# A change to a kernel

A Trainium2 kernel in raw Bass. Each change is traced through the code before it is run; then its result is given, and at the end why.

## The inputs

From the reference program:

~~~python
kernel_name = 'mk_cond_resid_d1_seqx_r2_cf21ce'
_drawn_inputs = setup_inputs
def setup_inputs(seed: int=0):
    np.random.seed(seed)
    _w = jnp.asarray
    def _rec_inputs():
        import jax
        import jax.numpy as jnp
        _rk = jax.random.key(seed)
        x = -0.0003929 + 0.9999 * jax.random.normal(jax.random.fold_in(_rk, 1), (32, 512, 512), jnp.float32)
        _lenS = 512 - jax.random.randint(jax.random.fold_in(_rk, 7), (32,), 0, max(1, 512 // 4) + 1, jnp.int32)
        _lenS2 = 512 - jax.random.randint(jax.random.fold_in(_rk, 8), (32,), 0, max(1, 512 // 4) + 1, jnp.int32)
        fside_Bx1x1024x16_0 = 0.00222621 + 0.99962 * jax.random.normal(jax.random.fold_in(_rk, 11), (32, 1, 512, 16), jnp.float32)
        cond_1024 = -0.00745576 + 0.997402 * jax.random.normal(jax.random.fold_in(_rk, 12), (32, 512), jnp.float32)
        return (x, fside_Bx1x1024x16_0, cond_1024)
    x, fside_Bx1x1024x16_0, cond_1024 = _rec_inputs()
    def _L0_cond_setup():
        import jax, jax.numpy as jnp
        import numpy as np
        B, F_, IN, OUT, R = (32, 256, 512, 512, 16)
        key = jax.random.key(seed)
        ks = jax.random.split(key, 6)
        x = jax.random.normal(ks[0], (B, F_, IN), dtype=jnp.float32)
        u = jax.random.normal(ks[1], (B, 1, OUT, R), dtype=jnp.float32)
        v = jax.random.normal(ks[2], (B, 1, IN, R), dtype=jnp.float32)
        b = jax.random.normal(ks[3], (B, 1, OUT), dtype=jnp.float32)
        lim = 1.0 / np.sqrt(IN)
        W = jax.random.uniform(ks[4], (OUT, IN), minval=-lim, maxval=lim, dtype=jnp.float32)
        fc_bias = jax.random.uniform(ks[5], (OUT,), minval=-lim, maxval=lim, dtype=jnp.float32)
        return {'x': x, 'u': u, 'v': v, 'b': b, 'W': W, 'fc_bias': fc_bias}
    _L0_cond_all = _L0_cond_setup()
    _L0_cond_in = {k: v for k, v in _L0_cond_all.items() if k in ('W', 'fc_bias')}
    del _L0_cond_all
    return {'x': x, 'fside_Bx1x1024x16_0': fside_Bx1x1024x16_0, 'cond_1024': cond_1024, 'L0_cond_W': _L0_cond_in['W'], 'L0_cond_fc_bias': _L0_cond_in['fc_bias']}
def setup_inputs(seed=0):
    import zlib
    import numpy as np
    out = dict(_drawn_inputs(seed))
    spreads = {}
    factors = {'fside_Bx1x1024x16_0': 8.0, 'L0_cond_fc_bias': 3.98}
    for name, (base, spread) in spreads.items():
        noise = np.random.default_rng([zlib.crc32(name.encode()), seed]).standard_normal(out[name].shape)
        drawn = base * np.exp(spread * noise) if base else spread * noise
        out[name] = jnp.asarray(drawn.astype(out[name].dtype))
    for name, factor in factors.items():
        out[name] = (out[name] * factor).astype(out[name].dtype)
    return out
~~~

## The kernel

This version passes the check below.

~~~python
from contextlib import ExitStack
import concourse.bass as bass
from concourse import mybir
P = 128
UNROLL = 4
def cond_residual_kernel(nc, x_t, w_t, factors, cond, fc_bias, out_t):
    fp32 = mybir.dt.float32
    fp32r = mybir.dt.float32r
    ALU = mybir.AluOpType
    ACT = mybir.ActivationFunctionType
    BATCHES, FEATURES, ROWS = x_t.shape
    CHUNKS = FEATURES // P
    GROUPS = BATCHES // UNROLL
    RANK = factors.shape[0] // UNROLL
    UPDATE_SCALE = 1.0 / (FEATURES * RANK)
    X_SLOTS = UNROLL
    SLOTS = 2
    TILES = 2
    TILE = P // TILES
    STACK_DMAS = 5 * TILES
    HALF = CHUNKS // 2
    PIECEWISE = 2
    WARM_UPS = 5
    PHASES = ((0, 1), (2, 3), (1, 0), (3, 2))
    ctx = ExitStack()
    with ctx:
        def sb(name, shape, dt):
            return ctx.enter_context(nc.sbuf_tensor(name, shape, dt))
        def ps(name, shape, dt):
            return ctx.enter_context(nc.psum_tensor(name, shape, dt))
        def sem(name):
            return ctx.enter_context(nc.semaphore(name))
        base_w = sb("base_w", [P, CHUNKS, FEATURES], fp32)
        full_w = sb("full_w", [P, CHUNKS, FEATURES], fp32)
        w_high = [sb(f"w_high{s}", [P, CHUNKS, FEATURES], fp32r) for s in range(SLOTS)]
        w_low = [sb(f"w_low{s}", [P, CHUNKS, FEATURES], fp32r) for s in range(SLOTS)]
        x_in = [sb(f"x_in{s}", [P, CHUNKS, ROWS], fp32) for s in range(X_SLOTS)]
        x_high = [sb(f"x_high{s}", [P, CHUNKS, ROWS], fp32r) for s in range(SLOTS)]
        x_low = [sb(f"x_low{s}", [P, CHUNKS, ROWS], fp32r) for s in range(SLOTS)]
        result = [sb(f"result{s}", [P, CHUNKS, ROWS], fp32) for s in range(SLOTS)]
        f_first = sb("f_first", [RANK, FEATURES], fp32)
        f_parts = sb("f_parts", [UNROLL * RANK, GROUPS, 3, FEATURES], fp32)
        f_stack = [sb(f"f_stack{s}", [P, 2, FEATURES], fp32r) for s in range(SLOTS)]
        cond_sb = sb("cond_sb", [P, BATCHES, CHUNKS], fp32)
        fc_sb = sb("fc_sb", [P, CHUNKS], fp32)
        bias = sb("bias", [P, BATCHES * CHUNKS], fp32)
        idle = sb("idle", [P, ROWS], mybir.dt.bfloat16)
        idle_gelu = sb("idle_gelu", [P, 1], fp32)
        update = ps("update", [P, CHUNKS, FEATURES], fp32)
        y = [ps(f"y{m}", [P, ROWS], fp32) for m in range(CHUNKS)]
        f_first_loaded = sem("f_first_loaded")
        f_loaded = [sem("f_loaded_group0"), sem("f_loaded_rest")]
        bias_loaded = sem("bias_loaded")
        w_loaded = [sem(f"w_loaded{c}") for c in range(CHUNKS)]
        x_first_loaded = [sem(f"x_first_loaded{c}") for c in range(CHUNKS)]
        x_loaded = [sem(f"x_loaded{s}") for s in range(X_SLOTS)]
        f_high_ready = sem("f_high_ready")
        f_low_ready = sem("f_low_ready")
        stacked = [sem(f"stacked{s}") for s in range(SLOTS)]
        bias_ready = sem("bias_ready")
        idle_zeroed = sem("idle_zeroed")
        update_ready = sem("update_ready")
        full_w_ready = sem("full_w_ready")
        w_high_ready = sem("w_high_ready")
        w_low_ready = sem("w_low_ready")
        x_high_ready = sem("x_high_ready")
        x_low_ready = sem("x_low_ready")
        half_summed = sem("half_summed")
        y_ready = sem("y_ready")
        gelu_ready = sem("gelu_ready")
        result_ready = sem("result_ready")
        stored = [sem(f"stored{s}") for s in range(SLOTS)]
        def made(b):
            if isinstance(b, int) and b < PIECEWISE:
                return CHUNKS * (b + 1)
            return CHUNKS * PIECEWISE + b - (PIECEWISE - 1)
        def piecewise(t, j):
            return isinstance(t, int) and UNROLL * t + j < PIECEWISE
        def batch_chunks(dram, b, chunks):
            return dram[bass.ds(b, 1)].rearrange("a (p c) f -> p (a c) f", c=CHUNKS)[:, chunks, :]
        def groups(engine, step):
            for j in range(UNROLL):
                step(0, j)
            with engine.Fori(1, GROUPS - 1) as t:
                for j in range(UNROLL):
                    step(t, j)
            for j in range(UNROLL):
                step(GROUPS - 1, j)
        def is_first(t, j):
            return isinstance(t, int) and t == 0 and j == 0
        def is_last(t, j):
            return isinstance(t, int) and t == GROUPS - 1 and j == UNROLL - 1
        def is_whole(t, j):
            return piecewise(t, j) or is_last(t, j)
        def half_rows(half):
            return slice(half * TILE, (half + 1) * TILE)
        def next_batch(t, j):
            return t + (j + 1) // UNROLL, (j + 1) % UNROLL
        def previous_batch(t, j):
            return (t, j - 1) if j else (t - 1, UNROLL - 1)
        block = ctx.enter_context(nc.Block())
        @block.sync
        def _(sp):
            def load_x(t, j):
                sp.dma_start(x_in[j][:, :, :],
                             batch_chunks(x_t, UNROLL * t + j, slice(0, CHUNKS))).then_inc(x_loaded[j], 16)
            def stack_factors(t, j):
                parts = f_parts[j * RANK:(j + 1) * RANK, bass.ds(t, 1), :, :].rearrange("r a h i -> r (a h) i")
                slot = j % SLOTS
                high, low = parts[:, 0:1, :], parts[:, 1:2, :]
                for copy in range(TILES):
                    row = copy * TILE
                    for g, sides, pair in ((0, slice(0, 2), high.to_broadcast([RANK, 2, FEATURES])),
                                           (1, slice(0, 2), parts[:, 0:2, :]),
                                           (2, slice(0, 1), low), (2, slice(1, 2), high),
                                           (3, slice(0, 2), low.to_broadcast([RANK, 2, FEATURES]))):
                        sp.dma_start(f_stack[slot][row + g * RANK:row + (g + 1) * RANK, sides, :].bitcast(fp32),
                                     pair).then_inc(stacked[slot], 16)
            sp.dma_start(f_first[:, :], factors[0:RANK, 0, :]).then_inc(f_first_loaded, 16)
            for c in range(CHUNKS):
                sp.dma_start(base_w[:, c, :], w_t[:, c, :]).then_inc(w_loaded[c], 16)
            load_x(0, 1)
            sp.dma_start(cond_sb[:, :, :], cond).then_inc(bias_loaded, 16)
            sp.dma_start(fc_sb[:, :], fc_bias).then_inc(bias_loaded, 16)
            sp.wait_ge(f_low_ready, 1)
            stack_factors(0, 1)
            stack_factors(0, 2)
            sp.dma_start(f_parts[:, 1:GROUPS, 2, :], factors[:, 1:GROUPS, :]).then_inc(f_loaded[1], 16)
            for j in range(2, X_SLOTS):
                load_x(0, j)
            def step(t, j):
                b = UNROLL * t + j
                last_group = isinstance(t, int) and t == GROUPS - 1
                if not (last_group and j >= UNROLL - 3):
                    t3, j3 = t + (j + 3) // UNROLL, (j + 3) % UNROLL
                    sp.wait_ge(update_ready, made(b + 1))
                    stack_factors(t3, j3)
                parts = [slice(0, HALF), slice(HALF, CHUNKS)]
                if is_last(t, j):
                    parts[1:] = [slice(m, m + 1) for m in range(HALF, CHUNKS)]
                for n, part in enumerate(parts):
                    sp.wait_ge(result_ready, 2 * b + n + 1)
                    sp.dma_start(batch_chunks(out_t, b, part),
                                 result[j % SLOTS][:, part, :]).then_inc(stored[j % SLOTS], 16)
                if j == 0 and not last_group:
                    sp.wait_ge(f_low_ready, t + 2)
                if not last_group:
                    load_x(t + 1, j)
            groups(sp, step)
            sp.wait_ge(stored[0], 2 * 16 * BATCHES // SLOTS)
            sp.wait_ge(stored[1], 2 * 16 * BATCHES // SLOTS + 16 * (HALF - 1))
        @block.scalar
        def _(act):
            def split_factors(t):
                act.wait_ge(f_loaded[0 if isinstance(t, int) and t == 0 else 1], 16)
                nc.scalar.activation(f_parts[:, bass.ds(t, 1), 0, :].bitcast(fp32r),
                                     f_parts[:, bass.ds(t, 1), 2, :], ACT.Copy).then_inc(f_high_ready, 1)
            def split_x(t, j):
                act.wait_ge(x_loaded[j], 16 * (t + 1) if j else 16 * t)
                b = UNROLL * t + j
                if not (isinstance(t, int) and b < SLOTS):
                    act.wait_ge(y_ready, CHUNKS * (b - 1))
                nc.scalar.activation(x_high[j % SLOTS][:, :, :], x_in[j][:, :, :],
                                     ACT.Copy).then_inc(x_high_ready, 1)
            def split_w(t, j):
                act.wait_ge(full_w_ready, made(UNROLL * t + j))
                nc.scalar.activation(w_high[j % SLOTS][:, :, :], full_w[:, :, :],
                                     ACT.Copy).then_inc(w_high_ready, 1)
            def high_pieces(b, c):
                if b == 0:
                    act.wait_ge(x_first_loaded[c], 16)
                else:
                    act.wait_ge(x_loaded[b], 16)
                nc.scalar.activation(x_high[b][:, c, :], x_in[b][:, c, :], ACT.Copy).then_inc(x_high_ready, 1)
                act.wait_ge(full_w_ready, CHUNKS * b + c + 1)
                nc.scalar.activation(w_high[b][:, c, :], full_w[:, c, :], ACT.Copy).then_inc(w_high_ready, 1)
            def gelu(t, j, m):
                b = UNROLL * t + j
                act.wait_ge(y_ready, CHUNKS * b + (m if is_whole(t, j) else m // TILES * TILES + 1) + 1)
                if m == 0 and not (isinstance(t, int) and b < SLOTS):
                    act.wait_ge(stored[j % SLOTS], 2 * 16 * (UNROLL // SLOTS * t + j // SLOTS))
                if m == 0 and is_first(t, j):
                    act.wait_ge(bias_ready, 1)
                nc.scalar.activation(result[j % SLOTS][:, m, :], y[m][:, :], ACT.Gelu,
                                     bias=bias[:, bass.ds(b * CHUNKS + m, 1)]).then_inc(gelu_ready, 1)
            for c in range(CHUNKS):
                act.dma_start(x_in[0][:, c, :],
                              x_t[0].rearrange("(p c) f -> p c f", c=CHUNKS)[:, c, :]).then_inc(x_first_loaded[c], 16)
                if c == 0:
                    act.dma_start(f_parts[:, 0, 2, :], factors[:, 0, :]).then_inc(f_loaded[0], 16)
            act.wait_ge(idle_zeroed, 1)
            nc.scalar.activation(idle_gelu[:, :], idle[:, 0:1], ACT.Gelu)
            for c in range(CHUNKS):
                high_pieces(0, c)
                if c == 0:
                    split_factors(0)
            def step(t, j):
                b = UNROLL * t + j
                last_group = isinstance(t, int) and t == GROUPS - 1
                tn, jn = next_batch(t, j)
                tp, jp = previous_batch(t, j)
                if not is_first(t, j) and not is_whole(tp, jp):
                    for m in range(TILES, CHUNKS):
                        gelu(tp, jp, m)
                if piecewise(tn, jn):
                    for c in range(CHUNKS // 2):
                        high_pieces(b + 1, c)
                elif not is_last(t, j):
                    split_x(tn, jn)
                    split_w(tn, jn)
                for m in range(CHUNKS if is_whole(t, j) else TILES):
                    gelu(t, j, m)
                if piecewise(tn, jn):
                    for c in range(CHUNKS // 2, CHUNKS):
                        high_pieces(b + 1, c)
                if j == 0 and not last_group:
                    split_factors(t + 1)
            groups(act, step)
        @block.vector
        def _(dve):
            def low_part(out, whole, high, ready):
                nc.vector.tensor_tensor(out, whole, high.bitcast(fp32), ALU.subtract).then_inc(ready, 1)
            def full_weights(chunks):
                nc.vector.scalar_tensor_tensor(full_w[:, chunks, :], update[:, chunks, :], UPDATE_SCALE,
                                               base_w[:, chunks, :], ALU.mult, ALU.add).then_inc(full_w_ready, 1)
            def low_factors(t):
                dve.wait_ge(f_high_ready, t + 1)
                low_part(f_parts[:, bass.ds(t, 1), 1, :].bitcast(fp32r), f_parts[:, bass.ds(t, 1), 2, :],
                         f_parts[:, bass.ds(t, 1), 0, :], f_low_ready)
            def pieces(b, c):
                n, one = CHUNKS * b + c + 1, slice(c, c + 1)
                dve.wait_ge(update_ready, n)
                if b == 0:
                    dve.wait_ge(w_loaded[c], 16)
                else:
                    dve.wait_ge(w_high_ready, n - CHUNKS)
                    dve.wait_ge(w_low_ready, n - CHUNKS)
                full_weights(one)
                dve.wait_ge(x_high_ready, n)
                low_part(x_low[b][:, one, :], x_in[b][:, one, :], x_high[b][:, one, :], x_low_ready)
                dve.wait_ge(w_high_ready, n)
                low_part(w_low[b][:, one, :], full_w[:, one, :], w_high[b][:, one, :], w_low_ready)
            for c in range(CHUNKS):
                pieces(0, c)
                if c == 0:
                    low_factors(0)
            dve.wait_ge(bias_loaded, 2 * 16)
            nc.vector.tensor_tensor(bias[:, :].rearrange("p (b m) -> p b m", m=CHUNKS), cond_sb[:, :, :],
                                    fc_sb[:, :].rearrange("p (a m) -> p a m", a=1)
                                    .to_broadcast([P, BATCHES, CHUNKS]), ALU.add).then_inc(bias_ready, 1)
            def add_x(t, j, chunks):
                dve.wait_ge(gelu_ready, CHUNKS * (UNROLL * t + j) + chunks.stop)
                part = result[j % SLOTS][:, chunks, :]
                nc.vector.tensor_tensor(part, part, x_in[j][:, chunks, :], ALU.add).then_inc(result_ready, 1)
            def finish_previous(t, j):
                if not is_first(t, j):
                    add_x(*previous_batch(t, j), slice(HALF, CHUNKS))
                if j == 1 and not (isinstance(t, int) and t == GROUPS - 1):
                    low_factors(t + 1)
            def step(t, j):
                b = UNROLL * t + j
                tn, jn = next_batch(t, j)
                slot = jn % SLOTS
                if piecewise(tn, jn):
                    for c in range(CHUNKS):
                        pieces(b + 1, c)
                elif not is_last(t, j):
                    dve.wait_ge(update_ready, made(b + 1))
                    dve.wait_ge(w_high_ready, made(b))
                    dve.wait_ge(w_low_ready, made(b))
                    full_weights(slice(0, CHUNKS))
                if not piecewise(t, j):
                    finish_previous(t, j)
                if not is_last(t, j) and not piecewise(tn, jn):
                    dve.wait_ge(x_high_ready, made(b + 1))
                    low_part(x_low[slot][:, :, :], x_in[jn][:, :, :], x_high[slot][:, :, :], x_low_ready)
                    dve.wait_ge(w_high_ready, made(b + 1))
                    low_part(w_low[slot][:, :, :], full_w[:, :, :], w_high[slot][:, :, :], w_low_ready)
                if piecewise(t, j):
                    finish_previous(t, j)
                add_x(t, j, slice(0, HALF))
            groups(dve, step)
            for m in range(HALF, CHUNKS):
                add_x(GROUPS - 1, UNROLL - 1, slice(m, m + 1))
        @block.gpsimd
        def _(pool):
            nc.gpsimd.memset(idle[:, :], 0.0).then_inc(idle_zeroed, 1)
        @block.tensor
        def _(pe):
            def high_high(slot, m, c):
                nc.tensor.matmul(y[m][:, :], w_high[slot][:, c, m * P:(m + 1) * P], x_high[slot][:, c, :],
                                 start=(c == 0), stop=False)
            def high_low(slot, m, c):
                nc.tensor.matmul(y[m][:, :], w_high[slot][:, c, m * P:(m + 1) * P], x_low[slot][:, c, :],
                                 start=False, stop=False)
            def low_high(slot, m, c):
                mm = nc.tensor.matmul(y[m][:, :], w_low[slot][:, c, m * P:(m + 1) * P], x_high[slot][:, c, :],
                                      start=False, stop=(c == CHUNKS - 1))
                if c == CHUNKS - 1:
                    mm.then_inc(y_ready, 1)
            def half_product(w, x, half, m, c, first, last):
                rows = half_rows(half)
                return nc.tensor.matmul(y[m][:, :], w[rows, c, m * P:(m + 1) * P], x[rows, c, :],
                                        start=first, stop=last)
            def halves(b, slot, phase):
                tiles = PHASES[phase]
                opens = phase < CHUNKS // TILES
                if opens:
                    pe.wait_ge(gelu_ready, CHUNKS * (b - 1) + max(tiles) + 1)
                else:
                    pe.wait_ge(half_summed, CHUNKS * (b - PIECEWISE) + max(tiles) + 1)
                for c in range(CHUNKS):
                    for half, m in enumerate(tiles):
                        half_product(w_high[slot], x_high[slot], half, m, c, opens and c == 0, False)
                    for half, m in enumerate(tiles):
                        half_product(w_high[slot], x_low[slot], half, m, c, False, False)
                if phase == 0:
                    pe.wait_ge(w_low_ready, made(b))
                for c in range(CHUNKS):
                    for half, m in enumerate(tiles):
                        mm = half_product(w_low[slot], x_high[slot], half, m, c, False,
                                          not opens and c == CHUNKS - 1)
                        if c == CHUNKS - 1:
                            mm.then_inc(half_summed if opens else y_ready, 1)
            def piece(b, c):
                n = CHUNKS * b + c + 1
                if c == CHUNKS - 1:
                    pe.wait_ge(x_low_ready, n)
                    pe.wait_ge(w_low_ready, n)
                    for m in range(CHUNKS):
                        high_high(b, m, c)
                        high_low(b, m, c)
                        low_high(b, m, c)
                    return
                pe.wait_ge(x_high_ready, n)
                pe.wait_ge(w_high_ready, n)
                for m in range(CHUNKS):
                    if b > 0 and c == 0:
                        pe.wait_ge(gelu_ready, CHUNKS * (b - 1) + m + 1)
                    high_high(b, m, c)
                pe.wait_ge(x_low_ready, n)
                for m in range(CHUNKS):
                    high_low(b, m, c)
                pe.wait_ge(w_low_ready, n)
                for m in range(CHUNKS):
                    low_high(b, m, c)
            def first_update(c):
                nc.tensor.matmul(update[:, c, :], f_first[:, c * P:(c + 1) * P], f_first[:, :],
                                 start=True, stop=True).then_inc(update_ready, 1)
            def rank_update(t, j):
                slot = j % SLOTS
                b = UNROLL * t + j
                uses = UNROLL // SLOTS * t + (j // SLOTS + 1 if slot else j // SLOTS)
                pe.wait_ge(stacked[slot], 16 * STACK_DMAS * uses)
                pe.wait_ge(full_w_ready, made(b - 1))
                for c in range(CHUNKS):
                    rows = half_rows(c % TILES)
                    mm = nc.tensor.matmul(update[:, c, :], f_stack[slot][rows, 0, c * P:(c + 1) * P],
                                          f_stack[slot][rows, 1, :], start=True, stop=True)
                    if piecewise(t, j) or c == CHUNKS - 1:
                        mm.then_inc(update_ready, 1)
            pe.wait_ge(idle_zeroed, 1)
            for _ in range(WARM_UPS):
                nc.tensor.matmul(y[0][:, :], idle[:, 0:P], idle[:, :], start=True, stop=True)
            pe.wait_ge(f_first_loaded, 16)
            for c in range(CHUNKS - 1):
                first_update(c)
            for c in range(CHUNKS):
                if c == 1:
                    first_update(CHUNKS - 1)
                if c == CHUNKS // 2:
                    rank_update(0, 1)
                piece(0, c)
            def step(t, j):
                b = UNROLL * t + j
                slot = j % SLOTS
                if is_first(t, j):
                    return
                if piecewise(t, j):
                    for c in range(CHUNKS):
                        if c == CHUNKS // 2:
                            rank_update(*next_batch(t, j))
                        piece(b, c)
                    return
                if not is_last(t, j):
                    rank_update(*next_batch(t, j))
                pe.wait_ge(w_high_ready, made(b))
                pe.wait_ge(x_low_ready, made(b))
                if not is_last(t, j):
                    for phase in range(CHUNKS):
                        halves(b, slot, phase)
                    return
                for m in range(CHUNKS):
                    pe.wait_ge(gelu_ready, CHUNKS * (b - 1) + m + 1)
                    for c in range(CHUNKS):
                        high_high(slot, m, c)
                        high_low(slot, m, c)
                    if m == 0:
                        pe.wait_ge(w_low_ready, made(b))
                    for c in range(CHUNKS):
                        low_high(slot, m, c)
            groups(pe, step)
def kernel(x, fside_Bx1x1024x16_0, cond_1024, L0_cond_W, L0_cond_fc_bias):
    import numpy as np
    import concourse.bacc as bacc
    from concourse import mybir as _mybir
    from concourse.bass_utils import run_bass_kernel_spmd
    x = np.asarray(x)
    batches, rows, features = x.shape
    chunks = features // P
    rank = fside_Bx1x1024x16_0.shape[-1]
    x_t = np.ascontiguousarray(x.transpose(0, 2, 1))
    w_t = np.ascontiguousarray(np.asarray(L0_cond_W).reshape(P, chunks, P, chunks).transpose(2, 3, 1, 0)
                               .reshape(P, chunks, features))
    factors = np.asarray(fside_Bx1x1024x16_0).reshape(batches // UNROLL, UNROLL, P, chunks, rank)
    factors = np.ascontiguousarray(factors.transpose(1, 4, 0, 3, 2).reshape(UNROLL * rank, batches // UNROLL, features))
    cond = np.ascontiguousarray(np.asarray(cond_1024).reshape(batches, P, chunks).transpose(1, 0, 2))
    fc_bias = np.ascontiguousarray(np.asarray(L0_cond_fc_bias).reshape(P, chunks))
    nc = bacc.Bacc("TRN2", target_bir_lowering=False, num_devices=1)
    arrays = {"x_t": x_t, "w_t": w_t, "factors": factors, "cond": cond, "fc_bias": fc_bias}
    args = [nc.dram_tensor(name, a.shape, _mybir.dt.from_np(a.dtype), kind="ExternalInput").ap()
            for name, a in arrays.items()]
    out_t = nc.dram_tensor("out_t", x_t.shape, _mybir.dt.float32, kind="ExternalOutput").ap()
    cond_residual_kernel(nc, *args, out_t)
    got = run_bass_kernel_spmd(nc, [arrays], core_ids=[0])
    return np.ascontiguousarray(got.results[0]["out_t"].transpose(0, 2, 1))
~~~

## The check

Each version is built for the chip and then run in the instruction-level simulator with its race detector on. The run must end, and the outputs must be finite and agree with the reference within bounds. A version can fail by a data race, a semaphore race, a deadlock, NaN or inf, wrong values, a read of memory that it has not written, or a refusal by the build. The simulator fills memory that was never written with NaN and refuses most reads of bytes that still belong to an earlier tile. The race detector takes semaphore waits and drains, with what follows from them, as order. Queue order serves between TensorE's matmuls and transposes, except in the row-tile case below; on another engine it does not order a compute instruction's write after an earlier compute instruction's read, whatever the distance. It also counts as data races, when nothing orders them, two engines on one PSUM bank and 32-partition quadrant, reads included; two matmuls from different row tiles of one tiling mode into one bank and quadrant; and two Pool instructions in which different Q7 cores both read or both write the same 16 partitions, the cores being counted from each operand's start partition. A wait on an engine's compute instruction covers its earlier compute instructions. Most reads of SBUF or PSUM bytes last written under another tensor's name are refused, padding included.

## Change 1, to the kernel above

~~~diff
--- before.py
+++ after.py
@@ -3,21 +3,23 @@
 from concourse import mybir
 P = 128
 UNROLL = 4
-def cond_residual_kernel(nc, x_t, w_t, factors, cond, fc_bias, out_t):
+def cond_residual_kernel(nc, x_t, w_t, first_factors, factors, cond, fc_bias, out_t):
     fp32 = mybir.dt.float32
     fp32r = mybir.dt.float32r
+    int32 = mybir.dt.int32
     ALU = mybir.AluOpType
     ACT = mybir.ActivationFunctionType
     BATCHES, FEATURES, ROWS = x_t.shape
     CHUNKS = FEATURES // P
     GROUPS = BATCHES // UNROLL
-    RANK = factors.shape[0] // UNROLL
+    RANK = factors.shape[1]
+    FIRST_ROWS = first_factors.shape[0]
+    COPIES = P // RANK
     UPDATE_SCALE = 1.0 / (FEATURES * RANK)
     X_SLOTS = UNROLL
     SLOTS = 2
     TILES = 2
     TILE = P // TILES
-    STACK_DMAS = 5 * TILES
     HALF = CHUNKS // 2
     PIECEWISE = 2
     WARM_UPS = 5
@@ -38,8 +40,12 @@
         x_high = [sb(f"x_high{s}", [P, CHUNKS, ROWS], fp32r) for s in range(SLOTS)]
         x_low = [sb(f"x_low{s}", [P, CHUNKS, ROWS], fp32r) for s in range(SLOTS)]
         result = [sb(f"result{s}", [P, CHUNKS, ROWS], fp32) for s in range(SLOTS)]
-        f_first = sb("f_first", [RANK, FEATURES], fp32)
-        f_parts = sb("f_parts", [UNROLL * RANK, GROUPS, 3, FEATURES], fp32)
+        f_first = sb("f_first", [P, FEATURES], fp32)
+        f_raw = [sb(f"f_raw{s}", [P, FEATURES], fp32) for s in range(UNROLL)]
+        f_high = [sb(f"f_high{s}", [P, FEATURES], fp32r) for s in range(SLOTS)]
+        rows = sb("rows", [P, 1], int32)
+        row_bit = sb("row_bit", [P, 2], int32)
+        low_rows = sb("low_rows", [P, 2], fp32)
         f_stack = [sb(f"f_stack{s}", [P, 2, FEATURES], fp32r) for s in range(SLOTS)]
         cond_sb = sb("cond_sb", [P, BATCHES, CHUNKS], fp32)
         fc_sb = sb("fc_sb", [P, CHUNKS], fp32)
@@ -49,14 +55,15 @@
         update = ps("update", [P, CHUNKS, FEATURES], fp32)
         y = [ps(f"y{m}", [P, ROWS], fp32) for m in range(CHUNKS)]
         f_first_loaded = sem("f_first_loaded")
-        f_loaded = [sem("f_loaded_group0"), sem("f_loaded_rest")]
+        f_first_zeroed = sem("f_first_zeroed")
+        f_loaded = [sem(f"f_loaded{s}") for s in range(UNROLL)]
+        rows_numbered = sem("rows_numbered")
         bias_loaded = sem("bias_loaded")
         w_loaded = [sem(f"w_loaded{c}") for c in range(CHUNKS)]
         x_first_loaded = [sem(f"x_first_loaded{c}") for c in range(CHUNKS)]
         x_loaded = [sem(f"x_loaded{s}") for s in range(X_SLOTS)]
         f_high_ready = sem("f_high_ready")
-        f_low_ready = sem("f_low_ready")
-        stacked = [sem(f"stacked{s}") for s in range(SLOTS)]
+        stack_ready = sem("stack_ready")
         bias_ready = sem("bias_ready")
         idle_zeroed = sem("idle_zeroed")
         update_ready = sem("update_ready")
@@ -98,43 +105,36 @@
             return t + (j + 1) // UNROLL, (j + 1) % UNROLL
         def previous_batch(t, j):
             return (t, j - 1) if j else (t - 1, UNROLL - 1)
+        def stacked_in(t, j):
+            return t + (j + 2) // UNROLL, (j + 2) % UNROLL
+        def has_stack(t, j):
+            return not (isinstance(t, int) and t == GROUPS - 1 and j >= UNROLL - 2)
         block = ctx.enter_context(nc.Block())
         @block.sync
         def _(sp):
             def load_x(t, j):
                 sp.dma_start(x_in[j][:, :, :],
                              batch_chunks(x_t, UNROLL * t + j, slice(0, CHUNKS))).then_inc(x_loaded[j], 16)
-            def stack_factors(t, j):
-                parts = f_parts[j * RANK:(j + 1) * RANK, bass.ds(t, 1), :, :].rearrange("r a h i -> r (a h) i")
-                slot = j % SLOTS
-                high, low = parts[:, 0:1, :], parts[:, 1:2, :]
-                for copy in range(TILES):
-                    row = copy * TILE
-                    for g, sides, pair in ((0, slice(0, 2), high.to_broadcast([RANK, 2, FEATURES])),
-                                           (1, slice(0, 2), parts[:, 0:2, :]),
-                                           (2, slice(0, 1), low), (2, slice(1, 2), high),
-                                           (3, slice(0, 2), low.to_broadcast([RANK, 2, FEATURES]))):
-                        sp.dma_start(f_stack[slot][row + g * RANK:row + (g + 1) * RANK, sides, :].bitcast(fp32),
-                                     pair).then_inc(stacked[slot], 16)
-            sp.dma_start(f_first[:, :], factors[0:RANK, 0, :]).then_inc(f_first_loaded, 16)
-            for c in range(CHUNKS):
-                sp.dma_start(base_w[:, c, :], w_t[:, c, :]).then_inc(w_loaded[c], 16)
+            def load_factors(t, j):
+                sp.dma_start(f_raw[j][:, :].rearrange("(n r) i -> n r i", n=COPIES),
+                             factors[bass.ds(UNROLL * t + j, 1)].to_broadcast([COPIES, RANK, FEATURES])
+                             ).then_inc(f_loaded[j], 16)
+            sp.dma_start(f_first[0:FIRST_ROWS, :], first_factors).then_inc(f_first_loaded, 16)
+            for c in range(CHUNKS):
+                sp.dma_start(base_w[:, c, :], w_t[c]).then_inc(w_loaded[c], 16)
+                if c == 1:
+                    load_factors(0, 1)
             load_x(0, 1)
             sp.dma_start(cond_sb[:, :, :], cond).then_inc(bias_loaded, 16)
             sp.dma_start(fc_sb[:, :], fc_bias).then_inc(bias_loaded, 16)
-            sp.wait_ge(f_low_ready, 1)
-            stack_factors(0, 1)
-            stack_factors(0, 2)
-            sp.dma_start(f_parts[:, 1:GROUPS, 2, :], factors[:, 1:GROUPS, :]).then_inc(f_loaded[1], 16)
-            for j in range(2, X_SLOTS):
-                load_x(0, j)
+            load_factors(0, 2)
+            load_x(0, 2)
+            load_factors(0, 3)
+            load_x(0, 3)
+            load_factors(1, 0)
             def step(t, j):
                 b = UNROLL * t + j
                 last_group = isinstance(t, int) and t == GROUPS - 1
-                if not (last_group and j >= UNROLL - 3):
-                    t3, j3 = t + (j + 3) // UNROLL, (j + 3) % UNROLL
-                    sp.wait_ge(update_ready, made(b + 1))
-                    stack_factors(t3, j3)
                 parts = [slice(0, HALF), slice(HALF, CHUNKS)]
                 if is_last(t, j):
                     parts[1:] = [slice(m, m + 1) for m in range(HALF, CHUNKS)]
@@ -142,19 +142,23 @@
                     sp.wait_ge(result_ready, 2 * b + n + 1)
                     sp.dma_start(batch_chunks(out_t, b, part),
                                  result[j % SLOTS][:, part, :]).then_inc(stored[j % SLOTS], 16)
-                if j == 0 and not last_group:
-                    sp.wait_ge(f_low_ready, t + 2)
                 if not last_group:
                     load_x(t + 1, j)
+                tn, jn = next_batch(t, j)
+                if not (isinstance(tn, int) and tn >= GROUPS - 1):
+                    sp.wait_ge(stack_ready, 2 * (UNROLL * tn + jn))
+                    load_factors(tn + 1, jn)
             groups(sp, step)
             sp.wait_ge(stored[0], 2 * 16 * BATCHES // SLOTS)
             sp.wait_ge(stored[1], 2 * 16 * BATCHES // SLOTS + 16 * (HALF - 1))
         @block.scalar
         def _(act):
-            def split_factors(t):
-                act.wait_ge(f_loaded[0 if isinstance(t, int) and t == 0 else 1], 16)
-                nc.scalar.activation(f_parts[:, bass.ds(t, 1), 0, :].bitcast(fp32r),
-                                     f_parts[:, bass.ds(t, 1), 2, :], ACT.Copy).then_inc(f_high_ready, 1)
+            def high_factors(t, j):
+                b = UNROLL * t + j
+                act.wait_ge(f_loaded[j], 16 * (t + 1) if j else 16 * t)
+                if not (isinstance(t, int) and b < SLOTS + 1):
+                    act.wait_ge(stack_ready, 2 * (b - SLOTS))
+                nc.scalar.activation(f_high[j % SLOTS][:, :], f_raw[j][:, :], ACT.Copy).then_inc(f_high_ready, 1)
             def split_x(t, j):
                 act.wait_ge(x_loaded[j], 16 * (t + 1) if j else 16 * t)
                 b = UNROLL * t + j
@@ -186,14 +190,12 @@
             for c in range(CHUNKS):
                 act.dma_start(x_in[0][:, c, :],
                               x_t[0].rearrange("(p c) f -> p c f", c=CHUNKS)[:, c, :]).then_inc(x_first_loaded[c], 16)
-                if c == 0:
-                    act.dma_start(f_parts[:, 0, 2, :], factors[:, 0, :]).then_inc(f_loaded[0], 16)
             act.wait_ge(idle_zeroed, 1)
             nc.scalar.activation(idle_gelu[:, :], idle[:, 0:1], ACT.Gelu)
             for c in range(CHUNKS):
                 high_pieces(0, c)
-                if c == 0:
-                    split_factors(0)
+                if c == 1:
+                    high_factors(0, 1)
             def step(t, j):
                 b = UNROLL * t + j
                 last_group = isinstance(t, int) and t == GROUPS - 1
@@ -208,13 +210,15 @@
                 elif not is_last(t, j):
                     split_x(tn, jn)
                     split_w(tn, jn)
+                    if not piecewise(t, j) and has_stack(t, j):
+                        high_factors(*stacked_in(t, j))
                 for m in range(CHUNKS if is_whole(t, j) else TILES):
                     gelu(t, j, m)
                 if piecewise(tn, jn):
                     for c in range(CHUNKS // 2, CHUNKS):
                         high_pieces(b + 1, c)
-                if j == 0 and not last_group:
-                    split_factors(t + 1)
+                if piecewise(t, j):
+                    high_factors(*stacked_in(t, j))
             groups(act, step)
         @block.vector
         def _(dve):
@@ -223,10 +227,16 @@
             def full_weights(chunks):
                 nc.vector.scalar_tensor_tensor(full_w[:, chunks, :], update[:, chunks, :], UPDATE_SCALE,
                                                base_w[:, chunks, :], ALU.mult, ALU.add).then_inc(full_w_ready, 1)
-            def low_factors(t):
-                dve.wait_ge(f_high_ready, t + 1)
-                low_part(f_parts[:, bass.ds(t, 1), 1, :].bitcast(fp32r), f_parts[:, bass.ds(t, 1), 2, :],
-                         f_parts[:, bass.ds(t, 1), 0, :], f_low_ready)
+            def stack_factors(t, j):
+                b = UNROLL * t + j
+                slot = j % SLOTS
+                dve.wait_ge(f_high_ready, b)
+                if not (isinstance(t, int) and b < SLOTS + 1):
+                    dve.wait_ge(update_ready, made(b - SLOTS))
+                for side in range(2):
+                    nc.vector.scalar_tensor_tensor(f_stack[slot][:, side, :], f_high[slot][:, :].bitcast(fp32),
+                                                   low_rows[:, side:side + 1], f_raw[j][:, :], ALU.mult,
+                                                   ALU.add).then_inc(stack_ready, 1)
             def pieces(b, c):
                 n, one = CHUNKS * b + c + 1, slice(c, c + 1)
                 dve.wait_ge(update_ready, n)
@@ -240,10 +250,16 @@
                 low_part(x_low[b][:, one, :], x_in[b][:, one, :], x_high[b][:, one, :], x_low_ready)
                 dve.wait_ge(w_high_ready, n)
                 low_part(w_low[b][:, one, :], full_w[:, one, :], w_high[b][:, one, :], w_low_ready)
+            nc.vector.memset(f_first[FIRST_ROWS:2 * FIRST_ROWS, :], 0.0).then_inc(f_first_zeroed, 1)
+            nc.vector.memset(f_first[2 * FIRST_ROWS:P, :], 0.0).then_inc(f_first_zeroed, 1)
+            dve.wait_ge(rows_numbered, 1)
+            for side, bit in ((0, 2 * RANK), (1, RANK)):
+                nc.vector.tensor_scalar(row_bit[:, side:side + 1], rows[:, :], bit, None, ALU.bitwise_and)
+                nc.vector.tensor_scalar(low_rows[:, side:side + 1], row_bit[:, side:side + 1], -1.0 / bit, None, ALU.mult)
             for c in range(CHUNKS):
                 pieces(0, c)
-                if c == 0:
-                    low_factors(0)
+                if c == 1:
+                    stack_factors(0, 1)
             dve.wait_ge(bias_loaded, 2 * 16)
             nc.vector.tensor_tensor(bias[:, :].rearrange("p (b m) -> p b m", m=CHUNKS), cond_sb[:, :, :],
                                     fc_sb[:, :].rearrange("p (a m) -> p a m", a=1)
@@ -255,8 +271,6 @@
             def finish_previous(t, j):
                 if not is_first(t, j):
                     add_x(*previous_batch(t, j), slice(HALF, CHUNKS))
-                if j == 1 and not (isinstance(t, int) and t == GROUPS - 1):
-                    low_factors(t + 1)
             def step(t, j):
                 b = UNROLL * t + j
                 tn, jn = next_batch(t, j)
@@ -276,6 +290,8 @@
                     low_part(x_low[slot][:, :, :], x_in[jn][:, :, :], x_high[slot][:, :, :], x_low_ready)
                     dve.wait_ge(w_high_ready, made(b + 1))
                     low_part(w_low[slot][:, :, :], full_w[:, :, :], w_high[slot][:, :, :], w_low_ready)
+                if has_stack(t, j):
+                    stack_factors(*stacked_in(t, j))
                 if piecewise(t, j):
                     finish_previous(t, j)
                 add_x(t, j, slice(0, HALF))
@@ -285,6 +301,7 @@
         @block.gpsimd
         def _(pool):
             nc.gpsimd.memset(idle[:, :], 0.0).then_inc(idle_zeroed, 1)
+            nc.gpsimd.iota(rows[:, :], [[0, 1]], base=0, channel_multiplier=1).then_inc(rows_numbered, 1)
         @block.tensor
         def _(pe):
             def high_high(slot, m, c):
@@ -350,10 +367,12 @@
             def rank_update(t, j):
                 slot = j % SLOTS
                 b = UNROLL * t + j
-                uses = UNROLL // SLOTS * t + (j // SLOTS + 1 if slot else j // SLOTS)
-                pe.wait_ge(stacked[slot], 16 * STACK_DMAS * uses)
-                pe.wait_ge(full_w_ready, made(b - 1))
+                pe.wait_ge(stack_ready, 2 * b)
+                if not piecewise(t, j):
+                    pe.wait_ge(full_w_ready, made(b - 1))
                 for c in range(CHUNKS):
+                    if piecewise(t, j):
+                        pe.wait_ge(full_w_ready, made(b - 2) + c + 1)
                     rows = half_rows(c % TILES)
                     mm = nc.tensor.matmul(update[:, c, :], f_stack[slot][rows, 0, c * P:(c + 1) * P],
                                           f_stack[slot][rows, 1, :], start=True, stop=True)
@@ -362,12 +381,11 @@
             pe.wait_ge(idle_zeroed, 1)
             for _ in range(WARM_UPS):
                 nc.tensor.matmul(y[0][:, :], idle[:, 0:P], idle[:, :], start=True, stop=True)
+            pe.wait_ge(f_first_zeroed, 2)
             pe.wait_ge(f_first_loaded, 16)
-            for c in range(CHUNKS - 1):
+            for c in range(CHUNKS):
                 first_update(c)
             for c in range(CHUNKS):
-                if c == 1:
-                    first_update(CHUNKS - 1)
                 if c == CHUNKS // 2:
                     rank_update(0, 1)
                 piece(0, c)
@@ -410,14 +428,16 @@
     chunks = features // P
     rank = fside_Bx1x1024x16_0.shape[-1]
     x_t = np.ascontiguousarray(x.transpose(0, 2, 1))
-    w_t = np.ascontiguousarray(np.asarray(L0_cond_W).reshape(P, chunks, P, chunks).transpose(2, 3, 1, 0)
-                               .reshape(P, chunks, features))
-    factors = np.asarray(fside_Bx1x1024x16_0).reshape(batches // UNROLL, UNROLL, P, chunks, rank)
-    factors = np.ascontiguousarray(factors.transpose(1, 4, 0, 3, 2).reshape(UNROLL * rank, batches // UNROLL, features))
+    w_t = np.ascontiguousarray(np.asarray(L0_cond_W).reshape(P, chunks, P, chunks).transpose(3, 2, 1, 0)
+                               .reshape(chunks, P, features))
+    factors = np.asarray(fside_Bx1x1024x16_0).reshape(batches, P, chunks, rank)
+    factors = np.ascontiguousarray(factors.transpose(0, 3, 2, 1).reshape(batches, rank, features))
+    first_factors = np.zeros((2 * rank, features), factors.dtype)
+    first_factors[:rank] = factors[0]
     cond = np.ascontiguousarray(np.asarray(cond_1024).reshape(batches, P, chunks).transpose(1, 0, 2))
     fc_bias = np.ascontiguousarray(np.asarray(L0_cond_fc_bias).reshape(P, chunks))
     nc = bacc.Bacc("TRN2", target_bir_lowering=False, num_devices=1)
-    arrays = {"x_t": x_t, "w_t": w_t, "factors": factors, "cond": cond, "fc_bias": fc_bias}
+    arrays = {"x_t": x_t, "w_t": w_t, "first_factors": first_factors, "factors": factors, "cond": cond, "fc_bias": fc_bias}
     args = [nc.dram_tensor(name, a.shape, _mybir.dt.from_np(a.dtype), kind="ExternalInput").ap()
             for name, a in arrays.items()]
     out_t = nc.dram_tensor("out_t", x_t.shape, _mybir.dt.float32, kind="ExternalOutput").ap()
~~~

### Trace

1. Hunks in order.
 - Signature and constants: `first_factors`, `RANK = factors.shape[1]` = 16, `FIRST_ROWS` = 32, `COPIES` = 8.
 - Buffers: `f_parts` goes. `f_raw` x4, `f_high` x2, `rows`, `row_bit`, `low_rows` come. `f_first` grows to 128 partitions.
 - Semaphores: `f_first_zeroed`, `f_loaded[0..3]`, `rows_numbered` and `stack_ready` are added. `stacked` and `f_low_ready` go.
 - Sync: `load_factors` replaces the stacking DMAs; new tail in `step`.
 - Scalar: `high_factors` replaces `split_factors`.
 - Vector: two memsets, the `row_bit`/`low_rows` setup, `stack_factors`.
 - Pool: an `iota`.
 - Tensor: new waits in `rank_update`; all four `first_update` calls come first.
 - Host: new layouts.

2. Space. The sixteen 8 KiB buffers (weights, x, results) make 128 KiB. `f_stack` adds 8, `f_raw` 8, `f_high` 4, `f_first` 2, `idle` 1 and small ones about 1, far below the roughly 208 KiB usable.

3. Does `first_update` read unwritten rows? It reads `f_first[:, ...]` over 128 partitions. The DMA writes 0:32, with zeros in 16:32 from the host. The memsets write 32:64 and 64:128. The tensor queue holds `wait_ge(f_first_zeroed, 2)` and `wait_ge(f_first_loaded, 16)`. All rows are covered.

4. Values. `rows` is 0..127. Side 0 masks 32 and side 1 masks 16; multiplied by -1/32 and -1/16 they give 0 or -1. `f_high*low_rows + f_raw` is then raw rounded to fp32r (the high part), or raw minus high. In each 64-row tile the four 16-row blocks pair high-high, high-low, low-high and low-low. The arithmetic is right.

5. Order of the setup on the vector queue:
 `tensor_scalar(row_bit[:, side:side + 1], rows[:, :], bit, None, ALU.bitwise_and)`
 `tensor_scalar(low_rows[:, side:side + 1], row_bit[:, side:side + 1], -1.0 / bit, ...)`
 The first reads `rows` behind `wait_ge(rows_numbered, 1)`, which is ordered. The second reads the same four bytes per partition that the instruction directly before it wrote. Is there any increment, wait or drain between them? None: neither instruction carries `then_inc`. The Trainium skill's VectorE page says the pipeline DRAIN does not make a same-engine read-after-write safe, and that a semaphore or an intervening DVE op is what removes a stale read. Here the pair is adjacent, twice. Elsewhere vector reads of its own output, such as `low_part` on `full_w`, stand behind `w_high_ready`, which ACT raises only after waiting on `full_w_ready`. This pair has no such chain, so it is a data race.

6. `low_rows` to `stack_factors(0, 1)`: `pieces(0, 0)` raises `full_w_ready`, ACT waits for it and raises `w_high_ready`, and the vector queue waits for that. A wait on a later vector instruction covers the earlier ones. That read is ordered.

7. `f_high` reuse. `high_factors` for batch b waits `stack_ready >= 2*(b-2)` from b=3. Batch 3 needs 2, both sides of batch 1, which last read slot 1. A middle batch 10 needs 16, batch 8 done. Batch 31 needs 58, batch 29 done.

8. `f_stack` reuse. `stack_factors` for batch b waits `update_ready >= made(b-2)`. Batch 3 needs made(1)=8: four first updates and four of batch 1. Batch 4 needs made(2)=9. Batch 31 needs made(29)=36. Matmuls on that slot are then complete. `rank_update` waits `2*b`: 2 for batch 1 and 62 for batch 31.

9. `update` bank overwrites. For b=1, chunk c waits `made(-1)+c+1` = c+1, which is `full_w` chunk c of batch 0 read. Batch 2 onward waits made(b-1). Each bank is free before its rewrite.

10. Deadlock over the new queue order? ACT puts `high_factors(0, 1)` after `high_pieces(0, 1)`; DVE stacks after `pieces(0, 1)`; PE needs it at c=2. In DVE step (0,1), `stack_factors(0, 3)` needs ACT past the four gelus of batch 1. Those need PE pieces of batch 1, whose low parts DVE made in step (0,0). The chain moves. In step (0,2), ACT runs `high_factors(1, 0)` before the gelus and waits for stack 4 from the earlier step. No cycle appears.

11. Factor loads. Step (0,0) has tn=0, jn=1: it waits 2 and loads batch 5 into `f_raw[1]`, free since batch 1's stack is done. At t=5, j=3 the loop loads (7,0), batch 28. What of t=6, j=3? `tn` is the register expression t+1 = 7, so `isinstance(tn, int)` is false and the guard does not fire. The queue waits `stack_ready >= 56` and runs `load_factors(8, 0)`, reading `factors[bass.ds(32, 1)]` from a tensor of 32 batches. That is one batch past the end, on every schedule. The steps of group 7 are Python integers and skip correctly. This second fault lies in loop trip t=6.

12. Operand legality. The memsets start at partitions 32 and 64. The `low_rows` scalar is a [P,1] fp32 operand, and both SBUF tensor inputs start at partition 0. The broadcast is on the DMA source, which may repeat.

13. Weighing. Two faults stand: the adjacent `row_bit` read-after-write with no semaphore, reached in the first microseconds, and the out-of-bounds load of batch 32 near the end of the loop. The first is met earlier in a run. The second would come first only if the builder bounds the register expression, which no printed line shows. The forecast is a data race on `row_bit`.

Verdict before the run: it fails with a data race (chance of passing: 6 in 100).

### Result

The version was refused by the build.

~~~text
AssertionError: Cannot rearrange SBTensorHandle or PSumTensorHandle across different partitions
  line 444, in kernel: cond_residual_kernel(nc, *args, out_t)
  line 113, in cond_residual_kernel: @block.sync
  line 126, in _: load_factors(0, 1)
  line 119, in load_factors: sp.dma_start(f_raw[j][:, :].rearrange("(n r) i -> n r i", n=COPIES),
~~~

## Trying a fix

The message says that an SBUF tensor cannot be rearranged across different partitions, in `load_factors(0, 1)`. Change 1 set it off with `f_raw[j][:, :].rearrange("(n r) i -> n r i", n=COPIES)`, which splits 128 partitions into 8 times 16, while an SBUF operand's partitions come from one leading dimension. The repair has to fill the same rows without that view: eight DMAs of 16 rows each, so `f_loaded[j]` rises by 16 * 8 = 128 per batch and the scalar wait must ask for that. No other printed line splits partitions. Two faults named by trace steps 5 and 11 lie behind the refusal: `row_bit` needs a semaphore, and trip t=6, j=3 asks for batch 32. Moving that load to the head of the next step keeps its queue place and lets `last_group` stop it.

~~~diff
--- before.py
+++ after.py
@@ -59,4 +59,5 @@
         f_loaded = [sem(f"f_loaded{s}") for s in range(UNROLL)]
         rows_numbered = sem("rows_numbered")
+        row_bit_ready = sem("row_bit_ready")
         bias_loaded = sem("bias_loaded")
         w_loaded = [sem(f"w_loaded{c}") for c in range(CHUNKS)]
@@ -117,7 +118,8 @@
                              batch_chunks(x_t, UNROLL * t + j, slice(0, CHUNKS))).then_inc(x_loaded[j], 16)
             def load_factors(t, j):
-                sp.dma_start(f_raw[j][:, :].rearrange("(n r) i -> n r i", n=COPIES),
-                             factors[bass.ds(UNROLL * t + j, 1)].to_broadcast([COPIES, RANK, FEATURES])
-                             ).then_inc(f_loaded[j], 16)
+                for n in range(COPIES):
+                    sp.dma_start(f_raw[j][n * RANK:(n + 1) * RANK, :],
+                                 factors[bass.ds(UNROLL * t + j, 1)].rearrange("a r i -> (a r) i")
+                                 ).then_inc(f_loaded[j], 16)
             sp.dma_start(f_first[0:FIRST_ROWS, :], first_factors).then_inc(f_first_loaded, 16)
             for c in range(CHUNKS):
@@ -136,4 +138,7 @@
                 b = UNROLL * t + j
                 last_group = isinstance(t, int) and t == GROUPS - 1
+                if not last_group and not is_first(t, j):
+                    sp.wait_ge(stack_ready, 2 * b)
+                    load_factors(t + 1, j)
                 parts = [slice(0, HALF), slice(HALF, CHUNKS)]
                 if is_last(t, j):
@@ -145,8 +150,4 @@
                 if not last_group:
                     load_x(t + 1, j)
-                tn, jn = next_batch(t, j)
-                if not (isinstance(tn, int) and tn >= GROUPS - 1):
-                    sp.wait_ge(stack_ready, 2 * (UNROLL * tn + jn))
-                    load_factors(tn + 1, jn)
             groups(sp, step)
             sp.wait_ge(stored[0], 2 * 16 * BATCHES // SLOTS)
@@ -156,5 +157,5 @@
             def high_factors(t, j):
                 b = UNROLL * t + j
-                act.wait_ge(f_loaded[j], 16 * (t + 1) if j else 16 * t)
+                act.wait_ge(f_loaded[j], 16 * COPIES * (t + 1) if j else 16 * COPIES * t)
                 if not (isinstance(t, int) and b < SLOTS + 1):
                     act.wait_ge(stack_ready, 2 * (b - SLOTS))
@@ -255,5 +256,6 @@
             dve.wait_ge(rows_numbered, 1)
             for side, bit in ((0, 2 * RANK), (1, RANK)):
-                nc.vector.tensor_scalar(row_bit[:, side:side + 1], rows[:, :], bit, None, ALU.bitwise_and)
+                nc.vector.tensor_scalar(row_bit[:, side:side + 1], rows[:, :], bit, None, ALU.bitwise_and).then_inc(row_bit_ready, 1)
+                dve.wait_ge(row_bit_ready, side + 1)
                 nc.vector.tensor_scalar(low_rows[:, side:side + 1], row_bit[:, side:side + 1], -1.0 / bit, None, ALU.mult)
             for c in range(CHUNKS):
~~~

Each destination is now a plain 16-partition slice, and the eight increments match the wait of 128 per batch. Step (0, 1) loads batch 5 behind `stack_ready` at 2, and step (6, 3) loads batch 31, the last. The `row_bit` wait orders each adjacent pair. The new count is safe because a slot's next load follows its stacking. What remains is the untested code behind the refusal, such as the integer mask and the `iota`; a pass is the likelier end. Chance of passing: 77 in 100.

The patched version passed the check.

The run confirms that the refusal is gone and the patched program meets the bounds; it was not run on a chip. The patch cures the fault for the check. It gives up the single broadcast DMA per batch for eight DMAs, and keeps the change otherwise. The `row_bit` wait and the moved load passed with the rest; no run tested either alone, so no run shows that either is needed.

## Why change 1 failed

The Trainium skill's SBUF page gives the rule that the refused view breaks: a compute operand's partitions come from dim 0 of its access pattern alone. Its DMA page says the same of the SBUF side of an ordinary DMA, where the steps of later dims stay inside one partition's row. The refused view put steps of 16 partitions in dim 0 and steps of one partition in the next dim. Before the change, the SBUF rearranges kept to it: `"r a h i -> r (a h) i"`, `"p (b m) -> p b m"` and `"p (a m) -> p a m"` leave dim 0 whole, and `stack_factors` reached its copies through row slices, with five DMAs for each copy.

On a chip. The build refuses this version, so no program exists and nothing reaches a chip.

The trace in hindsight. Step 12 is where the trace failed. It was to judge operand legality, but of the factor load it said only "The broadcast is on the DMA source, which may repeat" and never quoted the destination beside it. It thus took the view of `f_raw[j]` for a legal SBUF operand.

The missing order of step 5 follows from the printed lines and the skill page named there, but no run showed how the check would report it. The patched version raises `row_bit_ready` on each mask and waits for `side + 1` before the multiplication.

The load of batch 32 in step 11 also follows: at t = 6, j = 3 the call is `load_factors(8, 0)`. It was not run either. The patched version calls `load_factors(t + 1, j)` under `not last_group`, whose largest batch is 31.

Step 13 ranked these two by when a run meets them, although a refusal while the sync block is traced precedes any run. Its forecast of a data race was therefore not the result.

To carry over. When a change adds a `rearrange` on an SBUF or PSUM tensor, check that the pattern leaves dim 0, the partitions, whole and first, and check a DMA's destination as carefully as its source. Do this before ranking run-time faults, since a build refusal comes first.
